# Splitting the last token group's second layer norm, transposes and gate logits into two halves shared by ScalarE and VectorE

A Trainium2 kernel in raw Bass, reviewed for correctness before it was run.

## The reference

~~~python
import numpy as np
import jax
import jax.numpy as jnp
def _softmax(x, axis=-1):
    return jax.nn.softmax(x, axis=axis)
def _gelu(x):
    return jax.nn.gelu(x, approximate=True)
def _silu(x):
    return jax.nn.silu(x)
def _sigmoid(x):
    return jax.nn.sigmoid(x)
def _layernorm(x, axis=-1, eps=1e-05):
    m = jnp.mean(x, axis=axis, keepdims=True)
    v = jnp.var(x, axis=axis, keepdims=True)
    return (x - m) / jnp.sqrt(v + eps)
def _scatter_add(tgt, idx, src, axis=0):
    return tgt.at[idx].add(src)
def _segment_sum(src, seg, n):
    return jax.ops.segment_sum(src, seg, n)
kernel_name = 'mk_adaln_d1_jaxref_r8_b87bcb'
def setup_inputs(seed: int=0):
    np.random.seed(seed)
    _w = jnp.asarray
    def _L0_attn_setup():
        import jax, jax.numpy as jnp
        import numpy as np
        NHEAD = 8
        ATTN_EPS = 1e-06
        LN_EPS = 1e-05
        def _layernorm(y, g, b):
            mu = jnp.mean(y, axis=-1, keepdims=True)
            var = jnp.var(y, axis=-1, keepdims=True)
            return (y - mu) * jax.lax.rsqrt(var + LN_EPS) * g + b
        key = jax.random.key(seed)
        ks = jax.random.split(key, 6)
        B, L, D = (2, 1024, 128)
        s = 1.0 / np.sqrt(D)
        return {'x': jax.random.normal(ks[0], (B, L, D), jnp.float32), 'Wq': jax.random.normal(ks[1], (D, D), jnp.float32) * s, 'Wm': jax.random.normal(ks[2], (D, D), jnp.float32) * s, 'W1': jax.random.normal(ks[3], (D, 2 * D), jnp.float32) * s, 'W2': jax.random.normal(ks[4], (2 * D, D), jnp.float32) * (1.0 / np.sqrt(2 * D)), 'g1': jnp.ones((D,), jnp.float32), 'b1': jnp.zeros((D,), jnp.float32), 'g2': jnp.ones((D,), jnp.float32), 'b2': jnp.zeros((D,), jnp.float32)}
    _L0_attn_in = _L0_attn_setup()
    def _L0_ffn_setup():
        import jax, jax.numpy as jnp
        import numpy as np
        key = jax.random.key(seed)
        k0, k1, k2, k3 = jax.random.split(key, 4)
        B, S, D, F, E = (8, 256, 128, 256, 8)
        x = jax.random.normal(k0, (B, S, D), dtype=jnp.float32)
        Wg = jax.random.normal(k1, (D, E), dtype=jnp.float32) * 0.02
        W1 = jax.random.normal(k2, (E, D, F), dtype=jnp.float32) * 0.02
        W2 = jax.random.normal(k3, (E, F, D), dtype=jnp.float32) * 0.02
        return {'x': x, 'Wg': Wg, 'W1': W1, 'W2': W2}
    _L0_ffn_in = _L0_ffn_setup()
    _L0_c = _w((lambda *s: np.random.randn(*s).astype(np.float32) * 0.05)(2, 128))
    _L0_wmod = _w((lambda *s: np.random.randn(*s).astype(np.float32) * 0.05)(128, 6 * 128) * 128 ** (-0.5))
    _d = {'L0_attn_x': _L0_attn_in['x'], 'L0_attn_Wq': _L0_attn_in['Wq'], 'L0_attn_Wm': _L0_attn_in['Wm'], 'L0_attn_W1': _L0_attn_in['W1'], 'L0_attn_W2': _L0_attn_in['W2'], 'L0_attn_g1': _L0_attn_in['g1'], 'L0_attn_b1': _L0_attn_in['b1'], 'L0_attn_g2': _L0_attn_in['g2'], 'L0_attn_b2': _L0_attn_in['b2'], 'L0_ffn_Wg': _L0_ffn_in['Wg'], 'L0_ffn_W1': _L0_ffn_in['W1'], 'L0_ffn_W2': _L0_ffn_in['W2'], 'L0_c': _L0_c, 'L0_wmod': _L0_wmod}
    _x0 = _d['L0_attn_x']
    _d['L0_attn_x'] = jax.random.normal(jax.random.fold_in(jax.random.key(seed), 1), (2, 2048, 128), dtype=_x0.dtype)
    del _x0
    return _d
def reference(L0_attn_x, L0_attn_Wq, L0_attn_Wm, L0_attn_W1, L0_attn_W2, L0_attn_g1, L0_attn_b1, L0_attn_g2, L0_attn_b2, L0_ffn_Wg, L0_ffn_W1, L0_ffn_W2, L0_c, L0_wmod):
    def _L0_attn_ref(x, Wq, Wm, W1, W2, g1, b1, g2, b2):
        import jax, jax.numpy as jnp
        import numpy as np
        NHEAD = 8
        ATTN_EPS = 1e-06
        LN_EPS = 1e-05
        def _layernorm(y, g, b):
            mu = jnp.mean(y, axis=-1, keepdims=True)
            var = jnp.var(y, axis=-1, keepdims=True)
            return (y - mu) * jax.lax.rsqrt(var + LN_EPS) * g + b
        B, L, D = x.shape
        H = NHEAD
        d = D // H
        q = (x @ Wq).reshape(B, L, H, d)
        feat = jax.nn.elu(q) + 1.0
        Q = feat
        K = feat
        V = q / L
        KV = jnp.einsum('nshd,nshv->nhdv', K, V)
        Ksum = K.sum(axis=1)
        Z = 1.0 / (jnp.einsum('nlhd,nhd->nlh', Q, Ksum) + ATTN_EPS)
        msg = jnp.einsum('nlhd,nhdv,nlh->nlhv', Q, KV, Z) * L
        msg = msg.reshape(B, L, D) @ Wm
        x = x + _layernorm(msg, g1, b1)
        mlp = jax.nn.relu(msg @ W1) @ W2
        x = x + _layernorm(mlp, g2, b2)
        return x
    def _L0_ffn_ref(x, Wg, W1, W2):
        import jax, jax.numpy as jnp
        import numpy as np
        B, S, D = x.shape
        E = Wg.shape[1]
        T = B * S
        cap = max(1, T // E)
        xt = x.reshape(T, D)
        logits = xt @ Wg
        probs = jax.nn.softmax(logits, axis=-1)
        pT = probs.T
        _, top_idx = jax.lax.top_k(pT, cap)
        sel = jnp.zeros((E, T), dtype=bool).at[jnp.arange(E)[:, None], top_idx].set(True)
        masked = jnp.where(sel, pT, -jnp.inf)
        assigned = sel.any(axis=0)
        tok2exp = jnp.where(assigned, jnp.argmax(masked, axis=0), jnp.argmax(pT, axis=0))
        weights = jnp.take_along_axis(probs, tok2exp[:, None], axis=1)[:, 0]
        out = jnp.zeros_like(xt)
        for e in range(E):
            gate = jnp.where(tok2exp == e, weights, 0.0)
            h = jax.nn.gelu(xt @ W1[e], approximate=False) @ W2[e]
            out = out + gate[:, None] * h
        return out.reshape(B, S, D)
    x = L0_attn_x
    mod = (_silu(L0_c) @ L0_wmod).reshape(L0_c.shape[0], 6, 1, -1)
    sa, ca, ga, sb, cb, gb = (mod[:, 0], mod[:, 1], mod[:, 2], mod[:, 3], mod[:, 4], mod[:, 5])
    ga = (2 * (ga >= 0) - 1) * jnp.maximum(jnp.abs(ga), 0.25)
    gb = (2 * (gb >= 0) - 1) * jnp.maximum(jnp.abs(gb), 0.25)
    h = _layernorm(x, axis=-1) * (1 + ca) + sa
    x = x + ga * _L0_attn_ref(h, L0_attn_Wq, L0_attn_Wm, L0_attn_W1, L0_attn_W2, L0_attn_g1, L0_attn_b1, L0_attn_g2, L0_attn_b2)
    h = _layernorm(x, axis=-1) * (1 + cb) + sb
    x = x + gb * _L0_ffn_ref(h, L0_ffn_Wg, L0_ffn_W1, L0_ffn_W2)
    return x
_drawn_inputs = setup_inputs
def setup_inputs(seed=0):
    import zlib
    import numpy as np
    out = dict(_drawn_inputs(seed))
    spreads = {'L0_attn_g1': (1.0, 0.2),
     'L0_attn_b1': (0.0, 0.334),
     'L0_attn_g2': (1.0, 0.2),
     'L0_attn_b2': (0.0, 0.332)}
    factors = {'L0_ffn_Wg': 8.0, 'L0_ffn_W1': 8.0, 'L0_ffn_W2': 8.0}
    for name, (base, spread) in spreads.items():
        noise = np.random.default_rng([zlib.crc32(name.encode()), seed]).standard_normal(out[name].shape)
        drawn = base * np.exp(spread * noise) if base else spread * noise
        out[name] = jnp.asarray(drawn.astype(out[name].dtype))
    for name, factor in factors.items():
        out[name] = (out[name] * factor).astype(out[name].dtype)
    return out
~~~

## The kernel before

This version passed the check below.

Parts that the change does not touch are left out, as marked.

~~~python
from contextlib import ExitStack
import concourse.bass as bass
from concourse import mybir
F32 = mybir.dt.float32
BF16 = mybir.dt.bfloat16
I32 = mybir.dt.int32
ALU = mybir.AluOpType
ACT = mybir.ActivationFunctionType
AX = mybir.AxisListType
P = 128
B, L, D = 2, 2048, 128
H, HD = 8, 16
E, F = 8, 256
CAP = B * L // E
TB = L // P
NT = B * TB
GT = 4
G = NT // GT
GB = G // B
W = GT * P
LN_EPS = 1e-5
ATTN_EPS = 1e-6
BITS = 3
HALF = 15
ROUNDS = HALF // BITS
NC = 2 ** BITS
RQ = 4
DV = 5
NI = NT - GT + E - 1
R = NT - GT
RW = 4
RY = 4
AHEAD = 10
NP = NT - GT
NB = NP // 2
QUARTERS = (4, 4, 3, 3)
DG = G - 1
LOW = 1 << HALF
BIG = 8193
TINY = 2.0 ** -120
def build(nc, x, Wq, Wm, W1, W2, g1, b1, g2, b2, Wg, EW1, EW2, c, wmod, table, out):
    with ExitStack() as ctx:
        ctx.enter_context(nc.allow_low_precision(reason="sums kept in bf16 are whole numbers up to 256, which it holds exactly"))
        def sb(name, shape, dt=F32):
            return ctx.enter_context(nc.sbuf_tensor(name, shape, dt))
        def psum(name):
            return ctx.enter_context(nc.psum_tensor(name, [P, 512], F32))
        def sem(name):
            return ctx.enter_context(nc.semaphore(name))
# ... lines 50 to 110 left out
        def take(name, width):
            at = used[name]
            used[name] = at + width
            return spaces[name][:, at:at + width]
        def bf16(words, width, *dims):
            v = words.bitcast(BF16)
            return v.rearrange("p (t c) -> p t c", c=width) if not dims else v.rearrange("p (t v c) -> p t v c", v=dims[0], c=width)
        def bf16_pairs(words, *dims):
            v = words.bitcast(BF16)
            if len(dims) == 1:
                return v.rearrange("p (t c a) -> p t c a", c=dims[0], a=2)
            return v.rearrange("p (t v c a) -> p t v c a", v=dims[0], c=dims[1], a=2)
        ohlo = bf16_pairs(take("featT", NP * P // 2), P)
        ohhi = bf16_pairs(take("feat", NP * NP // 2), NP)
        ohi = bf16_pairs(take("feat", NP * 2 * NP // 2), 2, NP)
        ohit = bf16_pairs(take("feat", NP * NI // 2), NI)
        ohw = bf16_pairs(take("featT", NP * 3 * NI // 2), 3, NI)
        ecmp = take("feat", NI * E).rearrange("p (j e) -> p j e", e=E)
        row = rows2[:, :, :, :].rearrange("p a t d -> p (a t d)").rearrange("p (k c) -> p k c", c=2 * D)
        xt = x_sb
        junk = hT[:, :, :].rearrange("p a c -> p (a c)").bitcast(BF16).rearrange("p (n c) -> p n c", c=B * P)
        wcur = hid[:, :, :, 0:F].rearrange("p a f c -> p (a f) c")
        eh = u2[:, 0, :, :].rearrange("p (k a) d -> p k (a d)", k=2)
        ehd = tuple(v[:, :, :] for v in (ex, qT))
        accd = u2[:, 1, :, :]
        yde = [take(name, GT * D).rearrange("p (t d) -> p t d", d=D) for name in ("feat", "feat", "feat", "feat", "featT")]
        yde += [yd[:, k, :, :] for k in range(3)]
        gsel, yw = scr, t2
        pT, pF, pQ0, pQ1, pH0, pH1, pG, pL = (psum(n) for n in ("pT", "pF", "pQ0", "pQ1", "pH0", "pH1", "pG", "pL"))
        pQ, pH, pGL = (pQ0, pQ1), (pH0, pH1), (pG, pL)
        names = """ld_c ld_mod ld_wq ld_attn ld_moe consts
            silu_exp silu_done mod_cols cols_ready mod_rows rows_read sums_ready wmT_ready wmT_done wmw1_ready wmx_done qb_ready prep_done rows_done
            stats1 rs1 xn1 tx hT_done q_ready neg_done exp_done feat_done tf ft_done gt_done
            ks_done gts_done kv_ready kvt_done mall_ready mall_done
            den_ready z_done qp_done tq qT_done y1_ready m1_ready relu0 y2_ready sq1 sq2 u1_done u2_done yr_done x1_done
            stats3 rs3 nm_done xn3 tx3 h2_done lg_ready
            lmax exp2 probs prt_ready counts totals keys low_ready klo_ready over_ready sover_ready thr_bits thr_ready rsum_ready base_ready
            tab_done h2t_done acounts
            rank_ready rbase_ready slot_ready hi_ready inv_ready ohw_ready slots_done items_done
            xt_ready xt_done up_ready eh_done y_ready y_free gsel_done sum_done digits dve pool
            ld_w1d up_d gelu_d down_d copy_d acc_d out_d stored_d""".split()
        S = {n: sem(n) for n in names}
        ld_x = [sem(f"ld_x{g}") for g in range(G)]
        w_loaded = [sem(f"w_loaded{k}") for k in range(RW)]
        gathered = [sem(f"gathered{k}") for k in range(R)]
        scattered = sem("scattered")
        block = ctx.enter_context(nc.Block())
        def experts_of(engine, i):
            _, values = nc.values_load_multi_w_load_instructions(eid[0:1, i:min(i + RQ, NI)], engines=[engine])
            return [nc.s_assert_within(v, max(0, k - NP + 1), min(k, E - 1),
                                       skip_runtime_bounds_check_because="a piece's expert is counted from the experts' ends on the chip and"
                                                                         " lies between these for any input")
                    for k, v in enumerate(values, i)]
        def kv_bank(b):
            return (pH0, pL)[b][:, 0:P]
        def mall_bank(b):
            return (pH1[:, 0:D + F], pL[:, P:P + D + F])[b]
        def bgroup(t, g):
            return t[:, g * GT:(g + 1) * GT, :]
        def up_bank(k):
            return (pH0, pQ1, pF)[k % 3]
        def row4(r):
            return r.unsqueeze(1).to_broadcast([P, GT, D])
        @block.sync
        def _(sp):
            xv = x.rearrange("b (p t) d -> b p t d", p=P)
            tv = table.rearrange("(b p t) c -> b p t c", b=B, p=P)
            sp.dma_start(bgroup(x_sb, 0), xv[0, :, 0:GT, :]).then_inc(ld_x[0], 16)
            sp.dma_start(wmod_sb[:, :], wmod).then_inc(S["ld_mod"], 16)
            sp.dma_start(wq[:, :], Wq).then_inc(S["ld_wq"], 16)
            weights = [(wm[:, :], Wm), (w1[:, :], W1), (w2[:, :, :], W2.rearrange("(k p) d -> p k d", p=P))]
            for g in range(1, G):
                t0 = g % GB * GT
                if g > 1 and weights:
                    dst, src = weights.pop(0)
                    sp.dma_start(dst, src).then_inc(S["ld_attn"], 16)
                sp.dma_start(bgroup(x_sb, g), xv[g // GB, :, t0:t0 + GT, :]).then_inc(ld_x[g], 16)
            for k in range(2):
                sp.dma_start(ew[:, :, k * D:(k + 1) * D], EW2.rearrange("e (k p) d -> k p e d", p=P)[k]).then_inc(S["ld_moe"], 16)
            sp.dma_start(w1d[:, :, :], EW1.rearrange("e d f -> d e f")).then_inc(S["ld_w1d"], 16)
            for g in range(G):
                t0 = g % GB * GT
                sp.wait_ge(S["x1_done"], g + 1)
                sp.dma_start(tv[g // GB, :, t0:t0 + GT, D:2 * D], bgroup(x_sb, g)).then_inc(S["tab_done"], 16)
                if g < DG:
                    sp.wait_ge(S["h2t_done"], g + 1)
                    sp.dma_start(tv[g // GB, :, t0:t0 + GT, 0:D], bgroup(h2, g)).then_inc(S["tab_done"], 16)
                else:
                    sp.dma_start(tv[g // GB, :, t0:t0 + GT, 0:D], bgroup(x_sb, g)).then_inc(S["tab_done"], 16)
            sp.wait_ge(S["items_done"], 1)
            for i in range(NI):
# ... lines 202 to 213 left out
        def _(gp):
# ... lines 215 to 223 left out
            gp.affine_select(out=ident[:, :], in_=ident[:, :], compare_op=ALU.not_equal, fill=1.0, base=0,
                             pattern=[[-1, P]], channel_multiplier=1).then_inc(S["consts"], 1)
            def rsqrt(dst, src, tmp, scale, eps, width):
                link(gp.tensor_scalar(tmp, src, scale, eps, ALU.mult, ALU.add))
                return gp.tensor_tensor(dst, tmp, neghalf[:, 0:width], ALU.pow)
            def rs_a(g):
                gp.wait_ge(S["stats1"], g + 1)
                rsqrt(rs[:, g, :], mv[:, g, :, 1], ve[:, g, :], 1.0, LN_EPS, GT).then_inc(S["rs1"], 1)
            gp.memset(onesb[:, :], 1.0)
            gp.memset(same16[:, :], 1.0)
# ... lines 234 to 288 left out
                    steps_of(1, 1)
            gp.tensor_scalar(cur[:, 0, :], jc[:, :], float(NC ** (ROUNDS - 1) * LOW), -0.5 * LOW, ALU.mult, ALU.add)
            gp.tensor_scalar(cur[:, 1, :], jc[:, :], float(NC ** (ROUNDS - 1)), 0.5 * LOW - 0.5, ALU.mult, ALU.add)\
              .then_inc(S["consts"], 1)
            def qprime(g):
                gp.wait_ge(S["z_done"], g + 1)
                if g >= 2:
                    gp.wait_ge(S["tq"], g - 1)
                gp.wait_ge(S["ft_done"], g + 1)
                gp.tensor_tensor(qp[:, g % 2, :].rearrange("p (t c) -> p t c", c=HD),
                                 bgroup(feat, g).rearrange("p t (h c) -> p (t h) c", c=HD),
                                 z[:, g % 2, :].unsqueeze(2).to_broadcast([P, GT * H, HD]), ALU.mult).then_inc(S["qp_done"], 1)
            def yrs(g):
                gp.wait_ge(S["sq1"], g + 1)
                gp.wait_ge(S["sq2"], g + 1)
                if g >= RY:
                    gp.wait_ge(S["x1_done"], g - RY + 1)
                rsqrt(yr[:, g % RY, :], ssq[:, g % RY, :], yv[:, g % RY, :], 1.0 / D, LN_EPS, 2 * GT).then_inc(S["yr_done"], 1)
            def rs3(g):
                gp.wait_ge(S["stats3"], g + 1)
                rsqrt(rs[:, g, :], mv[:, g, :, 1], ve[:, g, :], 1.0, LN_EPS, GT).then_inc(S["rs3"], 1)
            def h2tok(g):
                gp.wait_ge(S["xn3"], g + 1)
                if g:
                    gp.wait_ge(S["h2t_done"], g)
                link(gp.tensor_tensor(t2[:, :, :], xn[:, g], row4(cbR[:, g // GB, :]), ALU.mult))
                gp.tensor_tensor(bgroup(h2, g), t2[:, :, :], row4(modr[:, g // GB, 3 * D:4 * D]), ALU.add).then_inc(S["h2t_done"], 1)
            for s in range(G + 6):
                if s < G:
                    qprime(s)
                if s == G + 2:
                    yrs(G - 1)
                if 0 <= s - 4 < G:
                    rs3(s - 4)
                if 0 <= s - 3 < G - 1:
                    yrs(s - 3)
            gp.wait_ge(S["keys"], 1)
            for g in range(DG):
                h2tok(g)
            gp.wait_ge(S["slots_done"], 1)
            gp.wait_ge(S["tab_done"], 16 * 2 * G)
            def gather(t):
                gp.indirect_dma_start(row[:, t, :], None, table[:, :], bass.IndirectOffsetOnAxis(gidx[:, t:t + 1], 0),
                                      bounds_check=B * L - 1, oob_is_err=False).then_inc(gathered[t], 16)
            def scatter(t):
                gp.indirect_dma_start(out.rearrange("b l d -> (b l) d"), bass.IndirectOffsetOnAxis(gidx[:, t:t + 1], 0),
                                      row[:, t, D:2 * D], None, bounds_check=B * L - 1, oob_is_err=False)\
                  .then_inc(scattered, 16)
            for t in range(NP):
                gather(t)
            for t in range(NP):
                gp.wait_ge(S["sum_done"], min(t + E, NI))
                scatter(t)
        @block.scalar
        def _(act):
            n = 0
            act.dma_start(cT[:, :], c.rearrange("b d -> d b"), allow_slow_non_contiguous=True).then_inc(S["ld_c"], 16)
            act.dma_start(wg[:, :], Wg).then_inc(S["ld_attn"], 16)
            for n, r in enumerate((g1, b1, g2, b2)):
                act.dma_start(rows[:, n, :], r.partition_broadcast(P)).then_inc(S["ld_attn"], 16)
            act.wait_ge(S["ld_c"], 16)
            act.activation(ec[:, :], cT[:, :], ACT.Exp, scale=-1.0).then_inc(S["silu_exp"], 1)
            act.wait_ge(S["cols_ready"], 1)
            def a_hT(g):
                b = g // GB
                act.wait_ge(S["tx"], g + 1)
                if g >= 2:
                    act.wait_ge(S["q_ready"], g - 1)
                act.activation(hT[:, g % 2, :], pT[:, :], ACT.Identity, bias=colm[:, 0, b:b + 1],
                               scale=colm[:, 1, b:b + 1]).then_inc(S["hT_done"], 1)
            def a_exp(g):
                act.wait_ge(S["q_ready"], g + 1)
                if g >= 2:
                    act.wait_ge(S["feat_done"], g - 1)
                act.activation(ex[:, g % 2, :], pQ[g % 2][:, :], ACT.Relu, scale=-1.0).then_inc(S["neg_done"], 1)
                act.wait_ge(S["neg_done"], g + 1)
                act.activation(ex[:, g % 2, :], ex[:, g % 2, :], ACT.Exp, scale=-1.0).then_inc(S["exp_done"], 1)
            def a_ft(g):
                act.wait_ge(S["tf"], g + 1)
                act.copy(bgroup(feat, g), pF[:, :].rearrange("p (t d) -> p t d", d=D)).then_inc(S["ft_done"], 1)
            def a_gts(b):
                act.wait_ge(S["gt_done"], GB * (b + 1))
# ... lines 371 to 374 left out
            for s in range(G + 2):
# ... lines 376 to 390 left out
                if s == 4:
                    act.copy(modr[:, :, 4 * D:5 * D], lv[:, :, D:2 * D]).then_inc(S["rows_read"], 1)
                    act.wait_ge(S["ld_wq"], 16)
                    for b in range(B):
                        act.activation(wqm[:, b, :], wq[:, :], ACT.Copy, scale=colm[:, 1, b:b + 1])
                if s == 5:
                    act.wait_ge(S["ld_attn"], 16 * 8)
                    act.wait_ge(S["sums_ready"], 1)
                    act.activation(wmx[:, 0:D], wm[:, :], ACT.Identity, bias=rowm[:, 0:1])
                    act.wait_ge(S["wmT_ready"], 1)
                    act.copy(wmT[:, :], pH0[:, 0:P]).then_inc(S["wmT_done"], 1)
# ... lines 402 to 408 left out
            for k in range(2):
                act.activation(w2[:, k, :], w2[:, k, :], ACT.Identity, bias=rowm[:, 1 + k:2 + k])
            def a_qT(g):
                act.wait_ge(S["tq"], g + 1)
                if g >= 2:
                    act.wait_ge(S["m1_ready"], g - 1)
                act.copy(qT[:, g % 2, :], pF[:, :]).then_inc(S["qT_done"], 1)
            def a_relu(g):
                act.wait_ge(S["m1_ready"], g + 1)
                if g >= 2:
                    act.wait_ge(S["y2_ready"], g - 1)
                act.activation(hid[:, g % 2, 0, :], pH0[:, :], ACT.Relu)
                act.activation(hid[:, g % 2, 1, :], pH1[:, :], ACT.Relu).then_inc(S["relu0"], 1)
            def a_square(g, k, ready, done):
                act.wait_ge(S[ready], g + 1)
                if g >= RY:
                    act.wait_ge(S["yr_done"], g - RY + 1)
                for t in range(GT):
                    last = act.activation(sqj[:, g % 2, k * GT + t, :], pQ[k][:, t * D:(t + 1) * D], ACT.Square,
                                          accum_out=ssq[:, g % RY, k * GT + t:k * GT + t + 1])
                last.then_inc(S[done], 1)
            def a_h2(g):
                b = g // GB
                act.wait_ge(S["tx3"], g + 1)
                if g >= 2:
                    act.wait_ge(S["lg_ready"], g - 1)
                act.activation(h2T[:, g % 2, :], pT[:, :], ACT.Identity, bias=colm[:, 2, b:b + 1],
                               scale=colm[:, 3, b:b + 1]).then_inc(S["h2_done"], 1)
            def a_xn3(g):
                act.wait_ge(S["nm_done"], g + 1)
                if g == 0:
                    act.wait_ge(S["gt_done"], G)
                for t in range(GT):
                    last = act.activation(xn[:, g, t, :], x_sb[:, g * GT + t, :], ACT.Identity, bias=nm[:, g, t:t + 1],
                                          scale=rs[:, g, t:t + 1])
                last.then_inc(S["xn3"], 1)
            for s in range(G + 7):
                if 0 <= s - 6 < G:
                    a_h2(s - 6)
                if 0 <= s - 1 < G:
                    a_qT(s - 1)
                if 0 <= s - 5 < G:
                    a_xn3(s - 5)
                if s == 2:
                    a_gts(1)
                if s == 4:
                    a_mall(1)
                if 0 <= s - 2 < G:
                    a_square(s - 2, 0, "y1_ready", "sq1")
                    a_relu(s - 2)
                if 0 <= s - 3 < G:
                    a_square(s - 3, 1, "y2_ready", "sq2")
            act.wait_ge(S["lmax"], 1)
            act.activation(pe_[:, :, :, :].rearrange("p b e t -> p (b e t)"), m1[:, :, :, :].rearrange("p b e t -> p (b e t)"),
                           ACT.Exp).then_inc(S["exp2"], 1)
            def d_gelu(k):
                e = k // 2
                act.wait_ge(S["up_d"], k + 1)
                if e >= 2:
                    act.wait_ge(S["down_d"], e - 1)
                act.activation(ehd[e % 2][:, k % 2, :], up_bank(k)[:, :], ACT.Gelu).then_inc(S["gelu_d"], 1)
            def d_copy(e):
                act.wait_ge(S["down_d"], e + 1)
                act.copy(yde[e], pQ0[:, :].rearrange("p (t d) -> p t d", d=D)).then_inc(S["copy_d"], 1)
            d_gelu(0)
            between = {0: (d_gelu, 1), 1: (d_gelu, 2), 3: (d_copy, 0), 4: (d_gelu, 3), 5: (d_gelu, 4), 7: (d_copy, 1), 8: (d_gelu, 5),
                       9: (d_gelu, 6)}
            for n in range(2 * ROUNDS):
                k = n // ROUNDS
                act.wait_ge(S["keys"], k + 1)
                if n:
                    act.wait_ge(S["digits"], 2 * n)
                keys = (khi, klo)[k]
                for j in range(DV, NC):
                    last = act.activation(junk[:, j, :], keys[:, :], ACT.Sign, bias=cur[:, k, j:j + 1], scale=-1.0,
                                          accum_out=cnt[:, j:j + 1])
                last.then_inc(S["acounts"], 1)
# ... lines 486 to 491 left out
            act.wait_ge(S["over_ready"], 1)
            act.activation(junk[:, 0, :], klo[:, :], ACT.Sign, bias=over[:, 0:1], scale=-1.0, accum_out=sover[:, 0:1])\
               .then_inc(S["sover_ready"], 1)
            d_gelu(7)
# ... lines 496 to 509 left out
            def a_xt(t):
                act.wait_ge(S["xt_ready"], t + 1)
                act.copy(xt[:, t, :], (pT, pF)[t % 2][:, 0:P]).then_inc(S["xt_done"], 1)
            def a_gelu(i):
                act.wait_ge(S["up_ready"], i + 1)
# ... lines 515 to 524 left out
        def _(te):
# ... lines 526 to 565 left out
            def p_den(g):
                b = g // GB
                if g >= 1:
                    te.wait_ge(S["z_done"], g)
                for t in range(GT):
                    mm = te.matmul(pG[:, t * H:(t + 1) * H], featT[:, (g * GT + t) * P:(g * GT + t + 1) * P],
                                   ksel[:, b, :], start=True, stop=True)
                mm.then_inc(S["den_ready"], 1)
            def p_tq(g):
                te.wait_ge(S["qp_done"], g + 1)
                if g >= 1:
                    te.wait_ge(S["qT_done"], g)
                for t in range(GT):
                    mm = te.transpose(pF[:, t * P:(t + 1) * P], qp[:, g % 2, t * P:(t + 1) * P], ident[:, :])
                mm.then_inc(S["tq"], 1)
            def p_rows(b):
                te.matmul(pH[b][:, 0:512], siluB[:, b, :], wmod_sb[:, 0:512], start=True, stop=True).then_inc(S["mod_rows"], 1)
            for s in range(G + 2):
# ... lines 584 to 611 left out
                if s == 5:
                    te.wait_ge(S["rows_read"], 1)
                    te.wait_ge(S["ld_attn"], 16 * 8)
                    te.transpose(pH0[:, 0:P], wm[:, :], ident[:, :]).then_inc(S["wmT_ready"], 1)
                    te.wait_ge(S["sums_ready"], 1)
                    for b in range(B):
# ... lines 618 to 626 left out
            def p_y1(g):
                b = g // GB
                te.wait_ge(S["qT_done"], g + 1)
                if g % GB == 0:
                    te.wait_ge(S["mall_done"], b + 1)
                if g >= 1:
                    te.wait_ge(S["u1_done"], g)
                for t in range(GT):
                    mm = te.matmul(pQ0[:, t * D:(t + 1) * D], qT[:, g % 2, t * P:(t + 1) * P], mall[:, b, 0:D],
                                   start=True, stop=True)
                mm.then_inc(S["y1_ready"], 1)
                if g >= 1:
                    te.wait_ge(S["relu0"], g)
                for f in range(2):
                    mm = te.matmul(pH[f][:, :], mall[:, b, D + f * P:D + (f + 1) * P], qT[:, g % 2, :], start=True, stop=True)
                mm.then_inc(S["m1_ready"], 1)
            def p_y2(g):
                te.wait_ge(S["relu0"], g + 1)
                if g >= 1:
                    te.wait_ge(S["u2_done"], g)
                for t in range(GT):
                    for f in range(2):
                        mm = te.matmul(pQ1[:, t * D:(t + 1) * D], hid[:, g % 2, f, t * P:(t + 1) * P], w2[:, f, :],
                                       start=(f == 0), stop=(f == 1))
                mm.then_inc(S["y2_ready"], 1)
            def p_tx3(g):
                te.wait_ge(S["xn3"], g + 1)
                if g >= 1:
                    te.wait_ge(S["h2_done"], g)
                for t in range(GT):
                    mm = te.transpose(pT[:, t * P:(t + 1) * P], xn[:, g, t, :], ident[:, :])
                mm.then_inc(S["tx3"], 1)
            def p_lg(g):
                te.wait_ge(S["h2_done"], g + 1)
                for t in range(GT):
                    k = g * GT + t
                    mm = te.matmul(pL[:, k * E:(k + 1) * E], h2T[:, g % 2, t * P:(t + 1) * P], wg[:, :], start=True, stop=True)
                mm.then_inc(S["lg_ready"], 1)
            for s in range(2, G + 8):
                if s < G:
                    p_den(s)
                if 0 <= s - 1 < G:
                    p_tq(s - 1)
                if s == 3:
                    p_kv(1)
                if s == 4:
                    p_mall(1)
                if s == G + 5:
                    p_lg(G - 2)
                if 0 <= s - 6 < G:
                    p_tx3(s - 6)
                if 0 <= s - 2 < G:
                    p_y1(s - 2)
                if 0 <= s - 3 < G:
                    p_y2(s - 3)
                if 0 <= s - 7 < G and s != G + 5:
                    p_lg(s - 7)
            def d_up(k):
                e, f = k // 2, k % 2
                if k >= 3:
                    te.wait_ge(S["gelu_d"], k - 2)
                te.matmul(up_bank(k)[:, :], w1d[:, e, f * P:(f + 1) * P], h2T[:, DG % 2, :], start=True, stop=True,
                          skip_group_check=True).then_inc(S["up_d"], 1)
            def d_down_half(e, h):
                if h == 0:
                    te.wait_ge(S["gelu_d"], 2 * e + 2)
                    if e:
                        te.wait_ge(S["copy_d"], e)
                for t in range(2 * h, 2 * h + 2):
                    for f in range(2):
                        mm = te.matmul(pQ0[:, t * D:(t + 1) * D], ehd[e % 2][:, f, t * P:(t + 1) * P], ew[:, e, f * D:(f + 1) * D],
                                       start=(f == 0), stop=(f == 1), skip_group_check=True)
                if h == 1:
                    mm.then_inc(S["down_d"], 1)
            def d_down(e):
                d_down_half(e, 0)
                d_down_half(e, 1)
            te.wait_ge(S["ld_w1d"], 16)
            te.wait_ge(S["ld_moe"], 32)
# ... lines 706 to 709 left out
            for b in range(B):
                mm = te.transpose(pT[:, b * P:(b + 1) * P], pr[:, b, :, :].rearrange("p e t -> p (e t)"), ident[:, :])
            mm.then_inc(S["prt_ready"], 1)
            d_up(1)
            for n in range(2 * ROUNDS):
# ... lines 715 to 722 left out
                step(*what)
            te.matmul(pL[:, 0:B * E], onesb[:, :], shift[:, 0, :], start=True, stop=False, skip_group_check=True)
            te.wait_ge(S["thr_bits"], 1)
            te.matmul(pG[:, 0:E], thi[:, 0:1].bitcast(F32).to_broadcast([P, P]), ident[:, 0:P:HD], start=True, stop=True)\
              .then_inc(S["thr_ready"], 1)
            d_up(8)
# ... lines 729 to 764 left out
            def p_xt(t):
                te.wait_ge(gathered[t], 16)
                te.transpose((pT, pF)[t % 2][:, 0:P], row[:, t, 0:D], ident[:, :]).then_inc(S["xt_ready"], 1)
            experts = []
            def p_up(i):
# ... lines 770 to 806 left out
        def _(dve):
# ... lines 808 to 813 left out
            def stats(g, ready):
# ... lines 815 to 817 left out
                for t in range(GT):
                    last = dve.bn_aggr(mv[:, g, t, :], bn[:, g, t, :])
                return last.then_inc(S[ready], 1)
            def normalise(g):
                for t in range(GT):
# ... lines 823 to 850 left out
            dve.tensor_scalar(colm[:, 1, :], colm[:, 1, :], 1.0, None, ALU.add)
            dve.tensor_scalar(colm[:, 3, :], colm[:, 3, :], 1.0, None, ALU.add).then_inc(S["cols_ready"], 1)
            dve.wait_ge(S["cols_ready"], 1)
            v_stats1(2)
# ... lines 855 to 885 left out
            def v_ksum(b):
                dve.wait_ge(S["feat_done"], GB * (b + 1))
                link(dve.reduce_sum(ksum[:, b:b + 1], ksp[:, b * GB:(b + 1) * GB], AX.X))
                dve.tensor_scalar(ksel[:, b, :], same16[:, 0:P:HD], ksum[:, b:b + 1], None, ALU.mult)
                dve.tensor_scalar(kdiag[:, b, :], ident[:, :], ksum[:, b:b + 1], None, ALU.mult).then_inc(S["ks_done"], 1)
            def v_kvt(b):
                dve.wait_ge(S["kv_ready"], b + 1)
                dve.tensor_tensor(kvt[:, b, :], kv_bank(b), same16[:, :], ALU.mult).then_inc(S["kvt_done"], 1)
            def v_acc(g):
# ... lines 895 to 897 left out
                link(dve.tensor_tensor(t2[:, :, :], t2[:, :, :], row4(rD[:, b, :]), ALU.add))
                link(dve.tensor_tensor(bgroup(x_sb, g), bgroup(x_sb, g), t2[:, :, :], ALU.add))
            for s in range(G + 1):
                if 0 <= s - 1 < G:
# ... lines 902 to 917 left out
            def v_z(g):
                dve.wait_ge(S["den_ready"], g + 1)
                if g >= 2:
                    dve.wait_ge(S["qp_done"], g - 1)
                link(dve.tensor_scalar(z[:, g % 2, :], pG[:, 0:GT * H], ATTN_EPS, None, ALU.add))
                dve.reciprocal(z[:, g % 2, :], z[:, g % 2, :]).then_inc(S["z_done"], 1)
            def v_u1(g):
                dve.wait_ge(S["sq1"], g + 1)
                dve.tensor_tensor(u1[:, g % 3], pQ0[:, :].rearrange("p (t d) -> p t d", d=D), row4(rB[:, g // GB, :]),
                                  ALU.mult).then_inc(S["u1_done"], 1)
            def v_u2(g):
                dve.wait_ge(S["sq2"], g + 1)
                dve.tensor_tensor(u2[:, g % 2], pQ1[:, :].rearrange("p (t d) -> p t d", d=D), row4(rC[:, g // GB, :]),
                                  ALU.mult).then_inc(S["u2_done"], 1)
            def v_xn3(g):
                dve.wait_ge(S["rs3"], g + 1)
                dve.scalar_tensor_tensor(nm[:, g, :], mv[:, g, :, 0], -1.0, rs[:, g, :], ALU.mult, ALU.mult).then_inc(S["nm_done"], 1)
            def v_x1(g):
                dve.wait_ge(S["yr_done"], g + 1)
                for u, n in ((u1[:, g % 3], 0), (u2[:, g % 2], GT)):
                    for t in range(GT):
                        x1 = x_sb[:, g * GT + t, :]
                        last = dve.scalar_tensor_tensor(x1, u[:, t, :], yr[:, g % RY, n + t:n + t + 1], x1, ALU.mult, ALU.add)
                    if n == 0:
                        link(last)
                last.then_inc(S["x1_done"], 1)
                if g == G - 1:
                    v_xn3(G - 2)
                dve.wait_ge(S["x1_done"], g + 1)
                stats(g, "stats3")
            for s in range(G + 6):
                if s < G:
                    v_z(s)
                if s == 1:
                    v_ksum(1)
                    prep_scales()
                    v_acc(0)
                if s == 2:
                    v_acc(1)
                if s == 3:
                    v_kvt(1)
                    v_acc(3)
                if s == 0:
                    v_acc(6)
                if 0 <= s - 5 < G and s - 5 != G - 2:
                    v_xn3(s - 5)
                if 0 <= s - 4 < G:
                    v_x1(s - 4)
                if 0 <= s - 2 < G:
                    v_u1(s - 2)
                if 0 <= s - 3 < G:
                    v_u2(s - 3)
                if 2 <= s <= 3:
                    v_acc(2 * s - 2)
                if s == 4:
                    v_acc(G - 1)
            def flat(t):
                return t[:, :, :, :].rearrange("p b e t -> p (b e t)")
            def over_e(t, op, src):
                return dve.tensor_reduce(t, src.rearrange("p b e t -> p b t e"), AX.X, op)
            def b_et(t):
                return t[:, :, :].unsqueeze(2).to_broadcast([P, B, E, TB])
            def be_(t):
                return t[:, :, :].unsqueeze(3).to_broadcast([P, B, E, TB])
            prep_gb()
            dve.wait_ge(S["consts"], 3)
            link(dve.tensor_copy(pH1[:, 0:2 * ROUNDS * NC], jst[:, :, :, :].rearrange("p k r c -> p (k r c)")))
            dve.wait_ge(S["lg_ready"], G)
            lg = pL[:, 0:NT * E].rearrange("p (b t e) -> p b e t", b=B, e=E)
            link(over_e(mx[:, :, :], ALU.max, lg))
            for b in range(B):
                last = dve.tensor_tensor(m1[:, b], lg[:, b], mx[:, b, :].unsqueeze(1).to_broadcast([P, E, TB]), ALU.subtract)
            last.then_inc(S["lmax"], 1)
            dve.wait_ge(S["exp2"], 1)
            link(over_e(sm[:, :, :], ALU.add, pe_[:, :, :, :]))
            link(dve.reciprocal(sm[:, :, :], sm[:, :, :]))
            for b in range(B):
                last = dve.tensor_tensor(pr[:, b], pe_[:, b], sm[:, b, :].unsqueeze(1).to_broadcast([P, E, TB]), ALU.mult)
# ... lines 996 to 998 left out
            dve.wait_ge(S["prt_ready"], 1)
            bits = pT[:, 0:B * P].bitcast(I32)
            link(dve.tensor_scalar(ki[:, 0, :], bits, ((1 << 30) - 1) & -LOW, None, ALU.bitwise_and))
            dve.wait_ge(S["consts"], 3)
# ... lines 1003 to 1006 left out
            def search(keys, k):
                for r in range(ROUNDS):
# ... lines 1009 to 1013 left out
                    if r + 1 < ROUNDS:
                        dve.tensor_scalar(pre[:, :], steps[:, k, r + 1, :], cur[:, k, 0:1], None, ALU.add)
                    else:
                        dve.tensor_copy(pre[:, 0:1], cur[:, k, 0:1])
                    if n == 0:
# ... lines 1019 to 1028 left out
            dve.wait_ge(S["klo_ready"], 1)
            dve.scalar_tensor_tensor(klo[:, :], khi[:, :], cur[:, 0, 0:1], klo[:, :], ALU.subtract, ALU.add).then_inc(S["keys"], 1)
            dve.wait_ge(S["keys"], 2)
            search(klo[:, :], 1)
# ... lines 1033 to 1079 left out
            for m in QUARTERS:
# ... lines 1081 to 1083 left out
                for v in range(2):
                    dve.tensor_tensor(ohi[:, bs, v, :, :], ohhi[:, bs, :, :], pair(val[:, v, ts], NP), ALU.mult)
                dve.tensor_tensor(ohlo[:, bs, :, :], count_to(P, m), pair(lob[:, ts], P), ALU.is_equal).then_inc(S["hi_ready"], 1)
            mxf = mx[:, :, :].rearrange("p b t -> p (b t)")
            dve.tensor_tensor(item[:, :], hib[:, :], expf[:, :, :].rearrange("p b t -> p (b t)"), ALU.add)
# ... lines 1089 to 1144 left out
            def dense_step(k):
# ... lines 1146 to 1160 left out
                elif k == E + 1:
                    dve.wait_ge(S["acc_d"], k + 1)
                    dve.tensor_tensor(bgroup(x_sb, DG), bgroup(x_sb, DG), accd, ALU.add).then_inc(S["out_d"], 1)
            for k in range(2):
                dve.memset(dig[:, k:k + 1], 0.0).then_inc(S["y_free"], 1)
# ... lines 1166 to 1176 left out
_INS = ['L0_attn_x', 'L0_attn_Wq', 'L0_attn_Wm', 'L0_attn_W1', 'L0_attn_W2', 'L0_attn_g1', 'L0_attn_b1', 'L0_attn_g2',
        'L0_attn_b2', 'L0_ffn_Wg', 'L0_ffn_W1', 'L0_ffn_W2', 'L0_c', 'L0_wmod']
def kernel(**inputs):
# ... lines 1180 to 1185 left out
    for name in _INS:
        a = _np.ascontiguousarray(inputs[name])
        arrays[f"in_{name}_dram"] = a
        args.append(nc.dram_tensor(f"in_{name}_dram", a.shape, _mybir.dt.from_np(a.dtype), kind="ExternalInput").ap())
    table = nc.dram_tensor("table_dram", (B * L, 2 * D), F32, kind="Internal").ap()
    out = nc.dram_tensor("out_dram", (B, L, D), F32, kind="ExternalOutput").ap()
# ... lines 1192 to 1195 left out
~~~

## The change

The last group of four token tiles sits on the critical path before routing, so its residual update, statistics, rsqrt, normalisation, transpose and modulation are cut into two halves of two tiles. The first half goes through ScalarE and `pT`. The second half is normalised and modulated on VectorE through `pF`, with new semaphores `x1_half`, `xn3_last` and `h2_last`. The pipelined loops are shortened and reordered so that the halves follow the earlier groups without waiting on each other.

~~~diff
--- before.py
+++ after.py
@@ -141,10 +141,10 @@
         names = """ld_c ld_mod ld_wq ld_attn ld_moe consts
             silu_exp silu_done mod_cols cols_ready mod_rows rows_read sums_ready wmT_ready wmT_done wmw1_ready wmx_done qb_ready prep_done rows_done
             stats1 rs1 xn1 tx hT_done q_ready neg_done exp_done feat_done tf ft_done gt_done
             ks_done gts_done kv_ready kvt_done mall_ready mall_done
-            den_ready z_done qp_done tq qT_done y1_ready m1_ready relu0 y2_ready sq1 sq2 u1_done u2_done yr_done x1_done
-            stats3 rs3 nm_done xn3 tx3 h2_done lg_ready
+            den_ready z_done qp_done tq qT_done y1_ready m1_ready relu0 y2_ready sq1 sq2 u1_done u2_done yr_done x1_done x1_half
+            stats3 rs3 nm_done xn3 xn3_last tx3 h2_done h2_last lg_ready
             lmax exp2 probs prt_ready counts totals keys low_ready klo_ready over_ready sover_ready thr_bits thr_ready rsum_ready base_ready
             tab_done h2t_done acounts
             rank_ready rbase_ready slot_ready hi_ready inv_ready ohw_ready slots_done items_done
             xt_ready xt_done up_ready eh_done y_ready y_free gsel_done sum_done digits dve pool
@@ -306,8 +306,12 @@
                 rsqrt(yr[:, g % RY, :], ssq[:, g % RY, :], yv[:, g % RY, :], 1.0 / D, LN_EPS, 2 * GT).then_inc(S["yr_done"], 1)
             def rs3(g):
                 gp.wait_ge(S["stats3"], g + 1)
                 rsqrt(rs[:, g, :], mv[:, g, :, 1], ve[:, g, :], 1.0, LN_EPS, GT).then_inc(S["rs3"], 1)
+            def rs3_half(h):
+                g, ts = G - 1, slice(2 * h, 2 * h + 2)
+                gp.wait_ge(S["stats3"], G + h)
+                rsqrt(rs[:, g, ts], mv[:, g, ts, 1], ve[:, g, ts], 1.0, LN_EPS, 2).then_inc(S["rs3"], 1)
             def h2tok(g):
                 gp.wait_ge(S["xn3"], g + 1)
                 if g:
                     gp.wait_ge(S["h2t_done"], g)
@@ -317,10 +321,13 @@
                 if s < G:
                     qprime(s)
                 if s == G + 2:
                     yrs(G - 1)
-                if 0 <= s - 4 < G:
+                if 0 <= s - 4 < G - 1:
                     rs3(s - 4)
+                if s - 4 == G - 1:
+                    rs3_half(0)
+                    rs3_half(1)
                 if 0 <= s - 3 < G - 1:
                     yrs(s - 3)
             gp.wait_ge(S["keys"], 1)
             for g in range(DG):
@@ -437,18 +444,25 @@
             def a_xn3(g):
                 act.wait_ge(S["nm_done"], g + 1)
                 if g == 0:
                     act.wait_ge(S["gt_done"], G)
-                for t in range(GT):
+                for t in range(GT if g < G - 1 else 2):
                     last = act.activation(xn[:, g, t, :], x_sb[:, g * GT + t, :], ACT.Identity, bias=nm[:, g, t:t + 1],
                                           scale=rs[:, g, t:t + 1])
                 last.then_inc(S["xn3"], 1)
-            for s in range(G + 7):
+            def a_h2_first():
+                act.wait_ge(S["tx3"], G)
+                act.wait_ge(S["lg_ready"], G - 2)
+                act.activation(h2T[:, (G - 1) % 2, 0:2 * P], pT[:, 0:2 * P], ACT.Identity, bias=colm[:, 2, B - 1:B],
+                               scale=colm[:, 3, B - 1:B]).then_inc(S["h2_done"], 1)
+            for s in range(G + 6):
+                if s == G + 4:
+                    a_xn3(G - 1)
                 if 0 <= s - 6 < G:
                     a_h2(s - 6)
                 if 0 <= s - 1 < G:
                     a_qT(s - 1)
-                if 0 <= s - 5 < G:
+                if 0 <= s - 5 < G - 1:
                     a_xn3(s - 5)
                 if s == 2:
                     a_gts(1)
                 if s == 4:
@@ -457,8 +471,9 @@
                     a_square(s - 2, 0, "y1_ready", "sq1")
                     a_relu(s - 2)
                 if 0 <= s - 3 < G:
                     a_square(s - 3, 1, "y2_ready", "sq2")
+            a_h2_first()
             act.wait_ge(S["lmax"], 1)
             act.activation(pe_[:, :, :, :].rearrange("p b e t -> p (b e t)"), m1[:, :, :, :].rearrange("p b e t -> p (b e t)"),
                            ACT.Exp).then_inc(S["exp2"], 1)
             def d_gelu(k):
@@ -661,27 +676,47 @@
                 for t in range(GT):
                     k = g * GT + t
                     mm = te.matmul(pL[:, k * E:(k + 1) * E], h2T[:, g % 2, t * P:(t + 1) * P], wg[:, :], start=True, stop=True)
                 mm.then_inc(S["lg_ready"], 1)
-            for s in range(2, G + 8):
+            def p_tx3_half(h):
+                if h == 0:
+                    te.wait_ge(S["xn3"], G)
+                    te.wait_ge(S["h2_done"], G - 1)
+                else:
+                    te.wait_ge(S["xn3_last"], 1)
+                for t in range(2 * h, 2 * h + 2):
+                    mm = te.transpose((pT, pF)[h][:, t * P:(t + 1) * P], xn[:, G - 1, t, :], ident[:, :])
+                mm.then_inc(S["tx3"], 1)
+            def p_lg_half(h):
+                te.wait_ge(S["h2_done"], G) if h == 0 else te.wait_ge(S["h2_last"], 1)
+                for t in range(2 * h, 2 * h + 2):
+                    k = (G - 1) * GT + t
+                    mm = te.matmul(pL[:, k * E:(k + 1) * E], h2T[:, (G - 1) % 2, t * P:(t + 1) * P], wg[:, :], start=True, stop=True)
+                return mm
+            for s in range(2, G + 5):
                 if s < G:
                     p_den(s)
                 if 0 <= s - 1 < G:
                     p_tq(s - 1)
                 if s == 3:
                     p_kv(1)
                 if s == 4:
                     p_mall(1)
-                if s == G + 5:
-                    p_lg(G - 2)
-                if 0 <= s - 6 < G:
+                if s < G + 1 and 0 <= s - 6 < G:
                     p_tx3(s - 6)
                 if 0 <= s - 2 < G:
                     p_y1(s - 2)
                 if 0 <= s - 3 < G:
                     p_y2(s - 3)
-                if 0 <= s - 7 < G and s != G + 5:
+                if s >= G + 1:
+                    p_tx3(s - 6)
+                if 0 <= s - 7 < G:
                     p_lg(s - 7)
+            p_tx3_half(0)
+            p_lg(G - 2)
+            p_tx3_half(1)
+            p_lg_half(0)
+            p_lg_half(1).then_inc(S["lg_ready"], 1)
             def d_up(k):
                 e, f = k // 2, k % 2
                 if k >= 3:
                     te.wait_ge(S["gelu_d"], k - 2)
@@ -940,13 +975,48 @@
                         last = dve.scalar_tensor_tensor(x1, u[:, t, :], yr[:, g % RY, n + t:n + t + 1], x1, ALU.mult, ALU.add)
                     if n == 0:
                         link(last)
                 last.then_inc(S["x1_done"], 1)
-                if g == G - 1:
-                    v_xn3(G - 2)
                 dve.wait_ge(S["x1_done"], g + 1)
                 stats(g, "stats3")
-            for s in range(G + 6):
+            def v_x1_half(h):
+                g, ts = G - 1, range(2 * h, 2 * h + 2)
+                for u, n in ((u1[:, g % 3], 0), (u2[:, g % 2], GT)):
+                    for t in ts:
+                        x1 = x_sb[:, g * GT + t, :]
+                        last = dve.scalar_tensor_tensor(x1, u[:, t, :], yr[:, g % RY, n + t:n + t + 1], x1, ALU.mult, ALU.add)
+                    if n == 0:
+                        link(last)
+                if h == 0:
+                    last.then_inc(S["x1_half"], 1)
+                    dve.wait_ge(S["x1_half"], 1)
+                else:
+                    last.then_inc(S["x1_done"], 1)
+                    dve.wait_ge(S["x1_done"], G)
+                for t in ts:
+                    last = dve.bn_stats(bn[:, g, t, :], x_sb[:, g * GT + t, :])
+                link(last)
+                for t in ts:
+                    last = dve.bn_aggr(mv[:, g, t, :], bn[:, g, t, :])
+                last.then_inc(S["stats3"], 1)
+            def v_last():
+                g = G - 1
+                dve.wait_ge(S["yr_done"], G)
+                v_x1_half(0)
+                v_xn3(G - 2)
+                v_x1_half(1)
+                dve.wait_ge(S["rs3"], G)
+                dve.scalar_tensor_tensor(nm[:, g, 0:2], mv[:, g, 0:2, 0], -1.0, rs[:, g, 0:2], ALU.mult, ALU.mult).then_inc(S["nm_done"], 1)
+                dve.wait_ge(S["rs3"], G + 1)
+                for t in (2, 3):
+                    last = dve.tensor_scalar(xn[:, g, t, :], x_sb[:, g * GT + t, :], mv[:, g, t, 0:1], rs[:, g, t:t + 1],
+                                             ALU.subtract, ALU.mult)
+                last.then_inc(S["xn3_last"], 1)
+                dve.wait_ge(S["tx3"], G + 1)
+                dve.wait_ge(S["lg_ready"], G - 2)
+                dve.tensor_scalar(h2T[:, g % 2, 2 * P:], pF[:, 2 * P:], colm[:, 3, B - 1:B], colm[:, 2, B - 1:B], ALU.mult, ALU.add)\
+                   .then_inc(S["h2_last"], 1)
+            for s in range(G + 4):
                 if s < G:
                     v_z(s)
                 if s == 1:
                     v_ksum(1)
@@ -958,11 +1028,11 @@
                     v_kvt(1)
                     v_acc(3)
                 if s == 0:
                     v_acc(6)
-                if 0 <= s - 5 < G and s - 5 != G - 2:
+                if 0 <= s - 5 < G - 2:
                     v_xn3(s - 5)
-                if 0 <= s - 4 < G:
+                if 0 <= s - 4 < G - 1:
                     v_x1(s - 4)
                 if 0 <= s - 2 < G:
                     v_u1(s - 2)
                 if 0 <= s - 3 < G:
@@ -970,8 +1040,9 @@
                 if 2 <= s <= 3:
                     v_acc(2 * s - 2)
                 if s == 4:
                     v_acc(G - 1)
+            v_last()
             def flat(t):
                 return t[:, :, :, :].rearrange("p b e t -> p (b e t)")
             def over_e(t, op, src):
                 return dve.tensor_reduce(t, src.rearrange("p b e t -> p b t e"), AX.X, op)
~~~

## The check

The check is the build for the chip, then a run in the instruction-level simulator with its race detector on. The run must end, and the outputs must be finite and agree with the reference within bounds. The ways it can end:

A. it passes
B. a data race: two accesses to the same memory (SBUF, PSUM or DRAM) that nothing orders, a PSUM bank conflict among them
C. a semaphore race: a wait that different increments can meet, or an increment or clear that is not ordered with a wait and can change what the wait sees
D. deadlock or hang: instructions wait on each other for ever, whether the build finds the cycle, the simulator stops, or the run times out
E. NaN or inf turns up in an output or on the way
F. wrong values: finite, but they differ from the reference by more than the check allows
G. a read of memory that was never written or still holds another tile's data, or an access out of bounds
H. the build refuses the kernel: no space, an operand or instruction that the hardware rules do not allow, or a check of the builder such as low-precision accumulation
I. the chip stops the program with an error

## The review, before the run

Sizes: NT = 32, GT = 4, G = 8, GB = 4, DG = 7. The last group is g = 7 and uses slot `h2T[:, 1, :]`.

**Statistics and rsqrt: safe.**
- `stats3` reaches 7 from `v_x1(0..6)`, then 8 and 9 from the halves. `rs3_half(h)` waits for 8 + h.
- `rs3` follows with 7, 8, 9. VectorE waits for 8 and 9.
- The halves touch disjoint columns of `rs`, `ve`, `mv` and `nm`.

**Residual: safe.** `x1_done` reaches 8 only after the second half, and VectorE waited on `x1_half` before that. The table store's wait for 8 therefore covers both halves.

**Progress: safe.**
- - `nm_done` runs 1..6 in the loop, 7 from `v_xn3(G - 2)`, then 8.
- TensorE runs `p_tx3(0..2)` early, `p_tx3(3..6)` late at s = 9..12, and `p_lg(0..5)` in the loop.
- `yrs(7)` needs `sq2` = 8, which ScalarE gives at s = 10. That needs `p_y2(7)`, which precedes `p_tx3(4)`.
- No cycle found. `lg_ready` ends at 8.

**`pF` reuse: safe.** `p_y1(7)` waited for `qT_done` = 8 before `p_tx3_half(1)` writes `pF`. VectorE reads it after `tx3` = 9, and TensorE waits on `h2_last` before `pF` is used by `d_up`. ScalarE reads `pT`, a different bank.

**`xn` second half: safe.** VectorE is behind `gt_done` through `yr_done` and ScalarE's earlier wait. TensorE waits on `xn3_last`.

**ScalarE loop bounds: least trusted.**
- The loop is now `for s in range(G + 6)`, so s runs 0..13.
- The guard `if 0 <= s - 6 < G: a_h2(s - 6)` is unchanged, and s = 13 gives `a_h2(7)`.
- The old `range(G + 7)` had an empty last trip, so dropping one trip removes nothing. Excluding group 7 would need `range(G + 5)` or a bound of G - 1.
- ScalarE therefore runs the full-width `a_h2(7)` and then `a_h2_first()` for the same group.

`a_h2(7)` waits for `tx3` >= 8 and `lg_ready` >= 6. Both are met after the first half's transposes and `p_lg(5)`. It then reads all 512 columns of `pT`; columns 256..511 still hold group 6. It writes all of `h2T[:, 1, :]` and raises `h2_done` to 8. Two conflicts follow.

1. VectorE writes `h2T[:, g % 2, 2 * P:]` after `tx3` >= 9 and `lg_ready` >= 6.
   - `tx3` = 9 depends on `xn3_last` and on `h2_done` = 7 (through `p_tx3_half(0)` and `p_lg(6)`), never on `a_h2(7)`.
   - Both engines write columns 256..511 of that slot with nothing ordering them. If ScalarE lands last, the second half becomes group 6's tokens.
2. `p_lg_half(0)` waits for `h2_done` >= G = 8, meant to come from `a_h2_first`. `a_h2(7)` already satisfies it.
   - `a_h2_first` then rewrites `h2T[:, 1, 0:2 * P]` while TensorE may read it in `p_lg_half(0)` or `d_up`. It rewrites the same values, but the accesses are unordered.

Only ScalarE increments `h2_done`, so each wait has a fixed meeting increment. This is a memory race rather than a semaphore race. The stale half of `pT` was written earlier, so it gives no NaN. Wrong logits are possible, but the race detector should object first.

**Build: safe.** Slices and widths are consistent: `neghalf[:, 0:2]`, two-tile APs, per-partition scalars from `mv`, `rs` and `colm`. `v_last` takes one PSUM input per instruction. Three extra semaphores stay below the 256 on the core, of which some are reserved.

**Numerics: safe.** Subtract-then-multiply matches scale with bias -mean·rs up to rounding.

Chances: A 5%, B 86%, C 2%, D 2%, E 0.5%, F 3%, G 0.5%, H 0.5%, I 0.5%.

Forecast: B

## The result

The version failed with a data race.

~~~text
RaceCondition: Single-core race (core 0)
WRITE(h2T) without proper synchronization with prior op WRITE(h2T) which is Activation instruction #181, but this WRITE is only synchronized with Activation instructions through #180.
Prior Instruction I-1403 : ACT Activation wait:S[lg_ready]>=6 out=[dt.float32@h2T_set+512:[[1024, 128], [1, 512]]] in=[dt.float32@pT_set:[[512, 128], [1, 512]], dt.float32@colm_set+5:[[8, 128], [1, 1]], dt.float32@colm_set+7:[[8, 128], [1, 1]], 0] func=ActivationFunctionType.Identity  update:S[h2_done]++1
Current Instruction I-1406 : ACT Activation wait:S[lg_ready]>=6 out=[dt.float32@h2T_set+512:[[1024, 128], [1, 256]]] in=[dt.float32@pT_set:[[512, 128], [1, 256]], dt.float32@colm_set+5:[[8, 128], [1, 1]], dt.float32@colm_set+7:[[8, 128], [1, 1]], 0] func=ActivationFunctionType.Identity  update:S[h2_done]++1
~~~

## The repair

A later version passed the same check. Against the failing version:

~~~diff
--- before.py
+++ after.py
@@ -451,19 +451,19 @@
                 last.then_inc(S["xn3"], 1)
             def a_h2_first():
                 act.wait_ge(S["tx3"], G)
                 act.wait_ge(S["lg_ready"], G - 2)
                 act.activation(h2T[:, (G - 1) % 2, 0:2 * P], pT[:, 0:2 * P], ACT.Identity, bias=colm[:, 2, B - 1:B],
                                scale=colm[:, 3, B - 1:B]).then_inc(S["h2_done"], 1)
             for s in range(G + 6):
                 if s == G + 4:
                     a_xn3(G - 1)
-                if 0 <= s - 6 < G:
+                if 0 <= s - 6 < G - 1:
                     a_h2(s - 6)
                 if 0 <= s - 1 < G:
                     a_qT(s - 1)
                 if 0 <= s - 5 < G - 1:
                     a_xn3(s - 5)
                 if s == 2:
                     a_gts(1)
                 if s == 4:
                     a_mall(1)
~~~

## Why

**The fault.** The change gives the last group, g = 7, its own ScalarE step, `a_h2_first()`, which writes the first 256 columns of its `h2T` slot. VectorE writes the other 256. The general step was left able to do the same group:

`if 0 <= s - 6 < G:` followed by `a_h2(s - 6)`.

With G = 8, `for s in range(G + 6):` runs s from 0 to 13, and s = 13 gives `a_h2(7)`. The old `range(G + 7)` had an empty trip at s = 14, so shortening the loop by one removed no call. The neighbouring guard was tightened (`if 0 <= s - 5 < G - 1:` for `a_xn3`); this one was not.

**How the message comes about.**
- I-1403 writes `h2T_set+512` with 512 columns, reads all 512 columns of `pT` and waits `lg_ready` >= 6. That is `a_h2(7)`: slot 7 % 2 = 1, wait g - 1 = 6.
- I-1406 writes the same start with 256 columns under the same wait. That is `a_h2_first()`.
- The second write needs proof that the first has completed. Its waits are `tx3` >= 8 and `lg_ready` >= 6.
- `tx3` = 8 comes from `p_tx3_half(0)`, which waited for `h2_done` >= G - 1 = 7, so it proves `a_h2(6)` complete. `lg_ready` = 6 comes from `p_lg(5)`, which proves only `a_h2(5)`.
- Neither reaches `a_h2(7)`. This fits "only synchronized with Activation instructions through #180" with the earlier write at #181: on ScalarE, `a_h2(6)` is the activation just before `a_h2(7)`.

In ordinary trips, two writes of one slot are two groups apart, and `lg_ready` >= g - 1 covers the older one. The extra call put two writes of one slot back to back.

**Other harm from the same call.** These follow from the code and were not reported, since the run stopped at the first race.
- VectorE's write of `h2T[:, g % 2, 2 * P:]` is not ordered with `a_h2(7)`, which covers the same columns. `a_h2(7)` would fill them from columns 256..511 of `pT`, which still hold group 6.
- `a_h2(7)` raises `h2_done` to 8. That releases `p_lg_half(0)` before `a_h2_first()` has signalled.

**The repair.** One line changes: `if 0 <= s - 6 < G - 1:`. The general step now ends with `a_h2(6)` at s = 12, and trip s = 13 is empty. For the last group, the slot's first half has one writer, `a_h2_first()`, and its second half has one, VectorE. `h2_done` = 8 now comes from `a_h2_first()` alone, so `p_lg_half(0)` waits for the right instruction.

This is a cure. The unwanted instruction is gone, along with both unreported conflicts, and no wait was added to quiet the checker. No other line of the repair is involved.

**Not settled.** The runs do not show whether the failing version would have produced wrong numbers, because the race check ended it. `range(G + 5)` would also drop the call (not run).

## On a chip

The reported pair alone would probably do no harm: where they overlap, both ScalarE instructions compute the same values from the same columns of `pT`, and the Trainium skill's PSUM page describes the ScalarE queue as strict FIFO. The same stray call can do harm, because by the code its write of columns 256..511 is unordered with VectorE's, and if it landed last, group 6's data would reach the last group's logits and its `d_up` matmuls. No run shown here was on a chip.

## The review in hindsight

The review named both the cause and the letter. The deciding step was the trip count: "The guard `if 0 <= s - 6 < G: a_h2(s - 6)` is unchanged, and s = 13 gives `a_h2(7)`", together with the remark that the old last trip was empty. It also gave the bound G - 1, which the repair uses.

One real flaw: its two listed conflicts pair ScalarE with VectorE and with TensorE, while the checker stopped on ScalarE against itself. Under point 2 it wrote "`a_h2_first` then rewrites `h2T[:, 1, 0:2 * P]`" and looked only for a racing reader. It did not ask whether that rewrite was ordered after `a_h2(7)`. The two waits in `a_h2_first`, `tx3` >= 8 and `lg_ready` >= 6, trace back no further than `a_h2(6)` and would have shown the reported pair.

## What to carry to other kernels

When the last item of a pipelined loop is peeled into its own routine, evaluate every guard of that loop at the last trips on each engine; shortening the range by one may remove only a trip that was already empty. Check that each buffer half has one writer for that item, and that each semaphore value the peeled code waits for is raised by the step it is meant to come from and not by a leftover call of the general step. Two ScalarE writes of the same bytes need a proven order too: this checker refused a ScalarE write whose waits did not reach back to an earlier ScalarE write of the same bytes.
